# A change to a kernel

A Trainium2 kernel in Tile. Each change is traced through the code before it is run; then its result is given, and at the end why.

## The inputs

From the reference program:

~~~python
kernel_name = 'mk_seq_postln_d1_jaxref_r4_a7640d'
_drawn_inputs = setup_inputs
def setup_inputs(seed: int=0):
    np.random.seed(seed)
    _w = jnp.asarray
    def _L0_attn_setup():
        import jax, jax.numpy as jnp
        import numpy as np
        B, S, D, H = (2, 512, 512, 16)
        HD = D // H
        key = jax.random.key(seed)
        kx, kq, kk, kv, ko = jax.random.split(key, 5)
        scale = 1.0 / np.sqrt(D)
        return {'x': jax.random.normal(kx, (B, S, D), dtype=jnp.float32), 'wq': jax.random.normal(kq, (D, D), dtype=jnp.float32) * scale, 'wk': jax.random.normal(kk, (D, D), dtype=jnp.float32) * scale, 'wv': jax.random.normal(kv, (D, D), dtype=jnp.float32) * scale, 'wo': jax.random.normal(ko, (D, D), dtype=jnp.float32) * scale}
    _L0_attn_in = _L0_attn_setup()
    def _L0_ffn_setup():
        import jax, jax.numpy as jnp
        import numpy as np
        RANK = 64
        SCALING = 1.0 / RANK
        TEMPERATURE = 1.0
        key = jax.random.key(seed)
        k_x, k_a, k_b, k_w = jax.random.split(key, 4)
        B_, S, D = (4, 512, 512)
        E, R, O = (8, RANK, 512)
        x = jax.random.normal(k_x, (B_, S, D), dtype=jnp.float32)
        A = jax.random.normal(k_a, (E, R, D), dtype=jnp.float32) * (1.0 / np.sqrt(D))
        Bw = jax.random.normal(k_b, (E, O, R), dtype=jnp.float32) * 0.02
        Wr = jax.random.normal(k_w, (E, D), dtype=jnp.float32) * (1.0 / np.sqrt(D))
        br = jnp.zeros((E,), dtype=jnp.float32)
        return {'x': x, 'A': A, 'B': Bw, 'Wr': Wr, 'br': br}
    _L0_ffn_in = _L0_ffn_setup()
    _d = {'L0_attn_x': _L0_attn_in['x'], 'L0_attn_wq': _L0_attn_in['wq'], 'L0_attn_wk': _L0_attn_in['wk'], 'L0_attn_wv': _L0_attn_in['wv'], 'L0_attn_wo': _L0_attn_in['wo'], 'L0_ffn_A': _L0_ffn_in['A'], 'L0_ffn_B': _L0_ffn_in['B'], 'L0_ffn_Wr': _L0_ffn_in['Wr'], 'L0_ffn_br': _L0_ffn_in['br']}
    _x0 = _d['L0_attn_x']
    _d['L0_attn_x'] = jax.random.normal(jax.random.fold_in(jax.random.key(seed), 1), (4, 1024, 512), dtype=_x0.dtype)
    del _x0
    return _d
def setup_inputs(seed=0):
    import zlib
    import numpy as np
    out = dict(_drawn_inputs(seed))
    spreads = {'L0_ffn_br': (0.0, 0.8)}
    factors = {'L0_ffn_A': 8.0, 'L0_ffn_B': 8.0, 'L0_ffn_Wr': 8.0}
    for name, (base, spread) in spreads.items():
        noise = np.random.default_rng([zlib.crc32(name.encode()), seed]).standard_normal(out[name].shape)
        drawn = base * np.exp(spread * noise) if base else spread * noise
        out[name] = jnp.asarray(drawn.astype(out[name].dtype))
    for name, factor in factors.items():
        out[name] = (out[name] * factor).astype(out[name].dtype)
    return out
~~~

## The kernel

This version passes the check below. Parts that the changes do not touch are left out, as marked.

~~~python
from contextlib import ExitStack
import concourse.bass as bass
import concourse.tile as tile
from concourse import mybir
from concourse.bass import ts
from concourse.masks import make_identity
from concourse._compat import with_exitstack
F32 = mybir.dt.float32
BF16 = mybir.dt.bfloat16
I32 = mybir.dt.int32
U32 = mybir.dt.uint32
AF = mybir.ActivationFunctionType
ALU = mybir.AluOpType
AX = mybir.AxisListType
PSUM = bass.MemoryType.PSUM
P = 128
HD = 32
GH = P // HD
QC = 256
NP = 3
EPS = 1e-5
def keep_order(tc):
    last = {}
    for i in list(tc.nc.cur_bb.bb.instructions):
        if i.engine in last:
            tc.add_manual_dep(
# ... lines 27 to 29 left out
                reason="program order",
            )
        last[i.engine] = i
@with_exitstack
def attention_then_experts(
    ctx: ExitStack,
    tc: tile.TileContext,
    x: bass.AP,
    xt: bass.AP,
    wq: bass.AP,
    wk: bass.AP,
    wv: bass.AP,
# ... lines 42 to 47 stand in the diff
    rank: int,
):
    nc = tc.nc
    pe, act, dve, pool, sync = nc.tensor, nc.scalar, nc.vector, nc.gpsimd, nc.sync
    B, S, D = x.shape
    E = wr.shape[1]
    C = D // P
    NK = S // P
# ... lines 56 to 68 stand in the diff
    dram = ctx.enter_context(tc.tile_pool(name="dram", bufs=1, space=bass.MemoryType.DRAM))
    psum = ctx.enter_context(tc.tile_pool(name="psum", bufs=1, space=PSUM))
    banks = [psum.tile([P, 512], F32, tag=f"bank{i}", name=f"bank{i}") for i in range(8)]
    turn_of = [0]
    def bank():
        turn_of[0] += 1
# ... lines 75 to 81 stand in the diff
        return t
    wq_sb, load_wq = weight("wq", wq)
    wk_sb, load_wk = weight("wk", wk)
# ... lines 85 to 92 stand in the diff
    pool.tensor_copy(ident_b, ident)
    ones_b = const.tile([P, P], BF16, tag="ones_b", name="ones_b")
    pool.memset(ones_b, 1.0)
    ones = const.tile([P, HD], F32, tag="ones", name="ones")
    pool.memset(ones, 1.0)
    power = const.tile([P, TQ], F32, tag="power", name="power")
    pool.memset(power, -0.5)
    rev = const.tile([P, NT, E], F32, tag="rev", name="rev")
    for e in range(E):
        pool.memset(rev[:, :, e], float(E - e))
    before_f = work.tile([P, P], F32, tag="both", name="before_f")
    pool.memset(before_f, 1.0)
    pool.affine_select(
        out=before_f,
        in_=before_f,
        compare_op=ALU.is_gt,
        fill=0.0,
        base=0,
        pattern=[[1, P]],
        channel_multiplier=-1,
    )
    before = const.tile([P, P], BF16, tag="before", name="before")
    pool.tensor_copy(before, before_f)
    upto = const.tile([P, E, E], F32, tag="upto", name="upto")
    pool.memset(upto, 0.0)
    for e in range(E):
        pool.memset(upto[:, e, : e + 1], 1.0)
    full = const.tile([P, NT], F32, tag="full", name="full")
    for m in range(NT):
        pool.memset(full[:, m : m + 1], float(P * m))
    order = const.tile([P, NX], F32, tag="order", name="order")
    for j in range(NX):
# ... lines 125 to 210 stand in the diff
            r = slice(j * HD, j * HD + NP)
# ... lines 212 to 218 stand in the diff
        for k in range(2):
# ... lines 220 to 231 stand in the diff
        if kp == 0:
            dens[u, c] = work.tile([P, GH * QC], F32, tag="dens", name="dens")
            pool.tensor_add(
                dens[u, c],
# ... lines 236 to 266 stand in the diff
        var = work.tile([P, TQ], F32, tag="var", name="var")
        pool.tensor_scalar_add(var, mv[:, :, 1], EPS)
        rstd = work.tile([P, TQ], F32, tag="rstd", name="rstd")
        pool.tensor_tensor(rstd, var, power, ALU.pow)
        return rstd
    def stats(mv, i, h):
# ... lines 273 to 307 stand in the diff
                ps = bank()
                for c in range(C):
                    pe.transpose(ps[:, ts(c, P)], self.h[TQ * n + i][:, ts(c, P)], ident)
                act.copy(self.hT[:, i], ps.rearrange("p (c q) -> p c q", q=P))
        def logits(self, n):
            if n == 0:
                self.lg = work.tile([P, NT, E], F32, tag="lg", name="lg", bufs=1)
            ps = bank()[:, : TQ * E].rearrange("p (t e) -> p t e", e=E)
            for i in range(TQ):
                for c in range(C):
                    pe.matmul(ps[:, i, :], self.hT[:, i, c, :], wr_sb[:, c, :], start=(c == 0), stop=(c == C - 1))
            dve.tensor_add(self.lg[:, ts(n, TQ), :], ps, br_sb.unsqueeze(1).to_broadcast((P, TQ, E)))
        def weigh_experts(self):
            best = work.tile([P, NT], F32, tag="best", name="best")
            dve.tensor_reduce(best, self.lg, axis=AX.X, op=ALU.max)
            dve.tensor_sub(self.lg, self.lg, best.unsqueeze(2).to_broadcast((P, NT, E)))
            self.ex = work.tile([P, NT, E], F32, tag="ex", name="ex", bufs=1)
            act.activation(self.ex, self.lg, AF.Exp)
        def choose(self):
            every = (P, NT, E)
            pick = work.tile([P, NT, E], F32, tag="pick", name="pick", bufs=1)
            dve.tensor_scalar(pick, self.lg, 0.0, None, ALU.is_equal)
            dve.tensor_mul(pick, pick, rev)
            first = work.tile([P, NT], F32, tag="first", name="first")
            dve.tensor_reduce(first, pick, axis=AX.X, op=ALU.max)
            self.one = work.tile([P, NT + 1, E], BF16, tag="one", name="one", bufs=1)
            dve.tensor_tensor(self.one[:, :NT], pick, first.unsqueeze(2).to_broadcast(every), ALU.is_equal)
            pool.memset(self.one[:, NT], 0.0)
            den = work.tile([P, NT], F32, tag="den", name="den")
            dve.tensor_reduce(den, self.ex, axis=AX.X, op=ALU.add)
            gate = work.tile([P, NT], F32, tag="gate", name="gate")
# ... lines 339 to 354 left out
        def seat(self):
# ... lines 356 to 366 left out
            tiles = work.tile([P, E], F32, tag="tiles", name="tiles")
            dve.tensor_reduce(tiles, wide[:, :E], axis=AX.X, op=ALU.add)
            dve.tensor_mul(wide[:, :E], tiles.unsqueeze(1).to_broadcast((P, E, E)), upto)
            end = work.tile([P, E], F32, tag="end", name="end")
            dve.tensor_reduce(end, wide[:, :E], axis=AX.X, op=ALU.add)
            base = work.tile([P, E], F32, tag="base", name="base")
# ... lines 373 to 376 left out
            slot = work.tile([P, NT], F32, tag="slot", name="slot")
            dve.tensor_reduce(slot, some, axis=AX.X, op=ALU.add)
            self.slot = work.tile([P, NT], U32, tag="slot_i", name="slot_i")
            dve.tensor_copy(self.slot, slot)
            dve.tensor_tensor(
                wide,
                end.unsqueeze(1).to_broadcast((P, NX, E)),
                order.unsqueeze(2).to_broadcast((P, NX, E)),
                ALU.is_le,
            )
            whose = work.tile([P, NX], F32, tag="whose", name="whose")
            dve.tensor_reduce(whose, wide, axis=AX.X, op=ALU.add)
# ... lines 389 to 406 stand in the diff
                self.expert[j] = sync.value_load(self.whose[0:1, j : j + 1], min_val=0, max_val=E - 1)
                self.wa[k, i] = work.tile([P, C, R], F32, tag="wa", name="wa", bufs=4)
                sync.dma_start(self.wa[k, i], wa[bass.ds(self.expert[j], 1)].rearrange("e p c r -> (e p) c r"))
        def load_down(self, k):
            self.wb[k] = work.tile([P, D], F32, tag="wb", name="wb", bufs=2)
            for i in range(2):
                sync.dma_start(
                    self.wb[k][ts(i, R), :],
                    wb[bass.ds(self.expert[2 * k + i], 1)].rearrange("e r d -> (e r) d"),
                )
        def turn_tokens(self, k):
            self.xT[k] = work.tile([P, TQ, C, P], F32, tag="hT", name="xsT")
# ... lines 419 to 423 left out
        def up(self, k):
            ps = bank()
            for c in range(C):
                for i in range(2):
                    pe.matmul(
                        ps[ts(i, R), :P], self.wa[k, i][:, c, :], self.xT[k][:, i, c, :], start=(c == 0), stop=(c == C - 1)
                    )
            self.u[k] = work.tile([P, P], F32, tag="u", name="u")
            act.copy(self.u[k], ps[:, :P])
        def down(self, k):
            tiles = [bank() for _ in range(2)]
            for i, ps in enumerate(tiles):
                pe.matmul(ps, self.u[k][ts(i, R), :], self.wb[k][ts(i, R), :], start=True, stop=True)
            mv = self.y_mv[k] = work.tile([P, TQ, 2], F32, tag="y_mv", name="y_mv")
            for i, ps in enumerate(tiles):
# ... lines 439 to 449 stand in the diff
                    in_=t[:, :D],
                    in_offset=None,
                    bounds_check=B * S - 1,
                    oob_is_err=False,
                )
        def step(self, x):
            if 0 <= x - 1 < NT:
                self.up(x - 1)
            if 0 <= x - 2 < NT:
# ... lines 459 to 583 stand in the diff
):
    import numpy as np
    import concourse.bacc as bacc
    from concourse.bass_utils import run_bass_kernel_spmd
    x, A, Bw, br = (np.asarray(a) for a in (L0_attn_x, L0_ffn_A, L0_ffn_B, L0_ffn_br))
    E, R, D = A.shape
    layouts = {
        "x": x,
        "xt": x.transpose(0, 2, 1),
        "wq": np.asarray(L0_attn_wq).T,
        "wk": np.asarray(L0_attn_wk).T,
        "wv": np.asarray(L0_attn_wv).T,
# ... lines 596 to 601 stand in the diff
    nc = bacc.Bacc("TRN2", target_bir_lowering=False, num_devices=1)
    arrays, args = {}, []
    for name, a in layouts.items():
        a = np.ascontiguousarray(a)
        arrays[f"in_{name}"] = a
        args.append(nc.dram_tensor(f"in_{name}", a.shape, mybir.dt.from_np(a.dtype), kind="ExternalInput").ap())
    args.append(nc.dram_tensor("out_0", x.shape, F32, kind="ExternalOutput").ap())
    with tile.TileContext(nc) as tc:
        attention_then_experts(tc, *args, R)
    r = run_bass_kernel_spmd(nc, [arrays], core_ids=[0])
    return r.results[0]["out_0"]
~~~

## The check

Each version is built for the chip and then run in the instruction-level simulator with its race detector on. The run must end, and the outputs must be finite and agree with the reference within bounds. A version can fail by a data race, a semaphore race, a deadlock, NaN or inf, wrong values, a read of memory that it has not written, or a refusal by the build. The simulator fills memory that was never written with NaN and refuses most reads of bytes that still belong to an earlier tile. Tile gives a tile its slot at its first write; tiles of one tag take their slots in the order in which the code first writes them, while other ready work may be reordered; a deadlock over slots is found when the kernel is built. The race detector takes semaphore waits and drains, with what follows from them, as order. Queue order serves between TensorE's matmuls and transposes, except in the row-tile case below; on another engine it does not order a compute instruction's write after an earlier compute instruction's read, whatever the distance. It also counts as data races, when nothing orders them, two engines on one PSUM bank and 32-partition quadrant, reads included; two matmuls from different row tiles of one tiling mode into one bank and quadrant; and two Pool instructions in which different Q7 cores both read or both write the same 16 partitions, the cores being counted from each operand's start partition. A wait on an engine's compute instruction covers its earlier compute instructions. Most reads of SBUF or PSUM bytes last written under another tensor's name are refused, padding included.

## Change 1, to the kernel above

~~~diff
--- before.py
+++ after.py
@@ -42,6 +42,7 @@
     wo: bass.AP,
     wa: bass.AP,
     wb: bass.AP,
+    wu: bass.AP,
     wr: bass.AP,
     br: bass.AP,
     out: bass.AP,
@@ -56,13 +57,16 @@
     NQ = S // QC
     TQ = QC // P
     NS = 2 * NK
+    KP = NK // 2
     HT = NK // 2
+    TS = 2 * HT
+    H2 = D // 2
     R = rank
     NT = S // P
     NX = 2 * NT
     W = D + 2
     NOWHERE = 1 << 20
-    assert P == 2 * R and NT + E - 1 <= NX and NS == NQ * NK // 2
+    assert P == 2 * R and NT + E - 1 <= NX and NS == NQ * KP == 2 * TS and E * R == D
     scaling = 1.0 / rank
     const = ctx.enter_context(tc.tile_pool(name="const", bufs=1))
     work = ctx.enter_context(tc.tile_pool(name="work", bufs=2))
@@ -75,7 +79,8 @@
         return banks[(turn_of[0] - 1) % len(banks)]
     def weight(name, src):
         w = const.tile([P, C, src.shape[1]], F32, tag=name, name=name)
-        return w, lambda eng: eng.dma_start(w, src.rearrange("(c p) o -> p c o", p=P))
+        rows = src.rearrange("(c p) o -> p c o", p=P)
+        return w, lambda eng, cols: eng.dma_start(w[:, :, cols], rows[:, :, cols])
     def load_xt(b, n):
         t = work.tile([P, C, QC], F32, tag="xT", name="xT", bufs=3)
         sync.dma_start(t, xt[b].rearrange("(c p) s -> p c s", p=P)[:, :, ts(n, QC)])
@@ -85,8 +90,13 @@
     wv_sb, load_wv = weight("wv", wv)
     wo_sb, load_wo = weight("wo", wo)
     wr_sb, load_wr = weight("wr", wr)
-    load_wq(sync)
-    load_wk(act)
+    load_wq(sync, slice(0, P))
+    load_wk(act, slice(0, P))
+    first_xt = [load_xt(0, n) for n in range(2)]
+    load_wv(act, slice(0, H2))
+    load_wq(sync, slice(P, D))
+    load_wk(act, slice(P, D))
+    load_wv(act, slice(H2, D))
     ident = const.tile([P, P], F32, tag="ident", name="ident")
     make_identity(nc, ident)
     ident_b = const.tile([P, P], BF16, tag="ident_b", name="ident_b")
@@ -125,86 +135,103 @@
         pool.memset(order[:, j : j + 1], float(j))
     place_of = const.tile([P, B * NT], I32, tag="place_of", name="place_of")
     pool.iota(place_of, pattern=[[P, B * NT]], base=0, channel_multiplier=1)
-    nothing = work.tile([P, W], F32, tag="h", name="nothing", bufs=NT)
+    nothing = const.tile([P, W], F32, tag="nothing", name="nothing")
     pool.memset(nothing, 0.0)
     pool.memset(nothing[:, D + 1 :].bitcast(I32), NOWHERE)
-    sorted_x = [dram.tile([NX * P, W], F32, tag=f"sorted{b}", name=f"sorted{b}") for b in range(B)]
+    sorted_x = [dram.tile([NX * P, W], F32, tag=f"sorted{b}", name=f"sorted{b}") for b in range(B - 1)]
     spread_m = [const.tile([P, HT, GH, HD], BF16, tag=f"sm{i}", name=f"sm{i}") for i in range(2)]
     for t in spread_m:
         pool.memset(t, 0.0)
-    load_wv(nc.gpsimd)
-    load_wo(nc.gpsimd)
-    load_wr(nc.gpsimd)
+    expand_f = work.tile([E, E, R], F32, tag="dens", name="expand_f")
+    pool.memset(expand_f, 0.0)
+    pool.affine_select(
+        out=expand_f,
+        in_=expand_f,
+        compare_op=ALU.not_equal,
+        fill=1.0,
+        base=0,
+        pattern=[[-1, E], [0, R]],
+        channel_multiplier=1,
+    )
+    expand = const.tile([E, E * R], BF16, tag="expand", name="expand")
+    pool.tensor_copy(expand, expand_f.rearrange("e i r -> e (i r)"))
+    load_wo(nc.gpsimd, slice(0, D))
+    load_wr(nc.gpsimd, slice(0, E))
     br_sb = const.tile([P, E], F32, tag="br", name="br_sb")
     nc.gpsimd.dma_start(br_sb, br.to_broadcast((P, E)))
     def split(n, parts, name):
         pool.tensor_copy(parts[0], n)
         r = n
         for i in range(1, NP):
-            rest = work.tile(list(n.shape), F32, tag=name, name=name, bufs=4)
+            rest = work.tile(list(n.shape), F32, tag=name, name=name, bufs=2)
             pool.tensor_tensor(rest, r, parts[i - 1], ALU.subtract)
             pool.tensor_copy(parts[i], rest)
             r = rest
     units = [(b, g) for b in range(B) for g in range(C)]
-    qk, vS, mT, aT, top, probs, dens = {}, {}, {}, {}, {}, {}, {}
-    def project_qk(u, n):
-        b, g = units[u]
-        s = {}
-        def load():
-            s["x"] = load_xt(b, n)
-        def run():
-            if n == 0:
-                qk[u] = work.tile([P, 2, S], F32, tag="qk", name="qk", bufs=3)
-            ps = bank()
-            for i, w in enumerate((wq_sb, wk_sb)):
-                for c in range(C):
-                    pe.matmul(
-                        ps[:, ts(i, QC)], w[:, c, ts(g, P)], s["x"][:, c, :], start=(c == 0), stop=(c == C - 1)
-                    )
-            act.copy(qk[u][:, :, ts(n, QC)], ps.rearrange("p (i q) -> p i q", q=QC))
-        return load, run
-    def project_v(b, n):
-        s = {}
-        def load():
-            s["x"] = load_xt(b, n)
-        def row(t):
-            def f():
-                if n == 0 and t == 0:
-                    vS[b] = [work.tile([P, NK, D // 2], F32, tag="v", name="v", bufs=3) for _ in range(2)]
-                ps = bank()
-                for c in range(C):
-                    pe.matmul(ps, s["x"][:, c, ts(t, P)], wv_sb[:, c, :], start=(c == 0), stop=(c == C - 1))
-                for i in range(2):
-                    act.copy(vS[b][i][:, n * TQ + t, :], ps[:, ts(i, D // 2)])
-            return f
-        return [(load if t == 0 else None, row(t)) for t in range(TQ)]
-    def scores(u, s):
-        t, n = divmod(s, 2)
-        if s == 0:
-            top[u] = work.tile([P, NK, GH, 2], F32, tag="top", name="top")
+    U = len(units)
+    LAST = U - C
+    maxima = [(u, t, n) for u in range(LAST) for t in range(NK) for n in range(2)]
+    maxima += [(LAST + g, TQ * c + t, n) for c in range(NQ) for g in range(C) for t in range(TQ) for n in range(2)]
+    weights = [(u, c, kp) for u in range(LAST) for c in range(NQ) for kp in range(KP)]
+    weights += [(LAST + g, c, kp) for c in range(NQ) for g in range(C) for kp in range(KP)]
+    qT, kT, vS, mT, aT, top, probs, dens = {}, {}, {}, {}, {}, {}, {}, {}
+    class Load:
+        def __init__(self, b, n):
+            self.b, self.n, self.x = b, n, None
+        def __call__(self):
+            self.x = load_xt(self.b, self.n)
+    def project_q(u, x):
+        ps = bank()[:, :QC]
+        for c in range(C):
+            pe.matmul(ps, wq_sb[:, c, ts(units[u][1], P)], x.x[:, c, :], start=(c == 0), stop=(c == C - 1))
+        qT[u, x.n] = work.tile([P, QC], F32, tag="q", name="q", bufs=3 * NQ)
+        act.copy(qT[u, x.n], ps)
+    def project_k(u, x):
+        if x.n == 0:
+            kT[u] = work.tile([P, S], F32, tag="k", name="k", bufs=5)
+        ps = bank()[:, :QC]
+        for c in range(C):
+            pe.matmul(ps, wk_sb[:, c, ts(units[u][1], P)], x.x[:, c, :], start=(c == 0), stop=(c == C - 1))
+        act.copy(kT[u][:, ts(x.n, QC)], ps)
+    def project_v(h, x, t):
+        if x.n == 0 and t == 0:
+            vS[x.b, h] = work.tile([P, NK, H2], F32, tag="v", name="v", bufs=3)
+        ps = bank()[:, :H2]
+        for c in range(C):
+            pe.matmul(ps, x.x[:, c, ts(t, P)], wv_sb[:, c, ts(h, H2)], start=(c == 0), stop=(c == C - 1))
+        act.copy(vS[x.b, h][:, x.n * TQ + t, :], ps)
+    def scores(s):
+        u, t, n = maxima[s]
+        i, here = divmod(s, TS)
+        if here == 0:
+            top[i] = work.tile([P, HT, GH, 2], F32, tag="top", name="top")
         tiles = [bank() for _ in range(GH)]
+        q = qT[u, t // TQ]
         for j, ps in enumerate(tiles):
             r = slice(j * HD, (j + 1) * HD)
-            pe.matmul(ps, qk[u][r, 0, ts(t, P)], qk[u][r, 1, ts(n, 512)], start=True, stop=True)
+            pe.matmul(ps, q[r, ts(t % TQ, P)], kT[u][r, ts(n, 512)], start=True, stop=True)
         for j, ps in enumerate(tiles):
-            dve.tensor_reduce(top[u][:, t, j, n : n + 1], ps, axis=AX.X, op=ALU.max, negate=True)
-        if s % (NS // 2) == NS // 2 - 1:
-            h = s // (NS // 2)
+            dve.tensor_reduce(top[i][:, here // 2, j, n : n + 1], ps, axis=AX.X, op=ALU.max, negate=True)
+        if here == TS - 1:
             m = work.tile([P, HT, GH], F32, tag="m", name="m")
-            parts = [spread_m[h][:, :, :, i] for i in range(NP)]
-            dve.tensor_reduce(m, top[u][:, ts(h, HT), :, :], axis=AX.X, op=ALU.min)
+            parts = [spread_m[i % 2][:, :, :, p] for p in range(NP)]
+            dve.tensor_reduce(m, top[i], axis=AX.X, op=ALU.min)
             split(m, parts, "mrest")
-    def turn_m(u, h):
+    def turn_m(i):
         ps = bank()
         for t in range(HT):
             pe.matmul(
-                ps[:, ts(t, P)], spread_m[h][:, t, :, :].rearrange("p j i -> p (j i)"), ident_b, start=True, stop=True
+                ps[:, ts(t, P)],
+                spread_m[i % 2][:, t, :, :].rearrange("p j i -> p (j i)"),
+                ident_b,
+                start=True,
+                stop=True,
             )
-        mT[u, h] = work.tile([P, HT * P], BF16, tag="mT", name="mT", bufs=3)
-        act.copy(mT[u, h], ps)
-    def weigh(u, s):
-        c, kp = divmod(s, NK // 2)
-        h, off = divmod(c * QC, HT * P)
+        mT[i] = work.tile([P, HT * P], BF16, tag="mT", name="mT", bufs=3)
+        act.copy(mT[i], ps)
+    def weigh(s):
+        u, c, kp = weights[s]
+        m = mT[s // TS][:, ts(s % TS // KP, QC)]
         tiles = [bank() for _ in range(GH)]
         rows = [slice(j * HD, (j + 1) * HD) for j in range(GH)]
         for j, ps in enumerate(tiles):
@@ -212,7 +239,7 @@
             pe.matmul(
                 ps.rearrange("p (k q) -> p k q", q=QC),
                 ones_b[r, :],
-                mT[u, h][r, off : off + QC].unsqueeze(1).to_broadcast((NP, 2, QC)),
+                m[r, :].unsqueeze(1).to_broadcast((NP, 2, QC)),
                 start=True,
                 stop=False,
             )
@@ -220,12 +247,12 @@
             for r, ps in zip(rows, tiles):
                 pe.matmul(
                     ps[:, ts(k, QC)],
-                    qk[u][r, 1, ts(2 * kp + k, P)],
-                    qk[u][r, 0, ts(c, QC)],
+                    kT[u][r, ts(2 * kp + k, P)],
+                    qT[u, c][r, :],
                     start=False,
                     stop=(k == 1),
                 )
-        pr = work.tile([P, 2, GH, QC], F32, tag="probs", name="probs", bufs=5)
+        pr = work.tile([P, 2, GH, QC], F32, tag="probs", name="probs", bufs=KP)
         probs[u, c, kp] = pr
         for j, ps in enumerate(tiles):
             act.activation(pr[:, :, j, :], ps.rearrange("p (k q) -> p k q", q=QC), AF.Exp)
@@ -236,31 +263,51 @@
                 pr[:, 0].rearrange("p j q -> p (j q)"),
                 pr[:, 1].rearrange("p j q -> p (j q)"),
             )
-        else:
+        elif 2 * kp < added(u):
             for k in range(2):
                 pool.tensor_add(dens[u, c], dens[u, c], pr[:, k].rearrange("p j q -> p (j q)"))
+    def added(u):
+        return NK if 0 < units[u][0] < B - 1 else NK - 2
+    def sum_up(ps, tiles):
+        for i, w in enumerate(tiles):
+            for j in range(GH):
+                pe.matmul(
+                    ps[j * HD : (j + 1) * HD, :], ones, w[:, j, :], start=(i == 0), stop=(i == len(tiles) - 1)
+                )
     def combine(u, c):
         b, g = units[u]
         ps = bank()
-        v = vS[b][g // 2]
+        v = vS[b, g // 2]
         for k in range(NK):
             for j in range(GH):
                 col = (g % 2) * P + j * HD
                 pe.matmul(
-                    ps[j * HD : (j + 1) * HD, 0:QC],
+                    ps[j * HD : (j + 1) * HD, :QC],
                     v[:, k, col : col + HD],
                     probs[u, c, k // 2][:, k % 2, j, :],
                     start=(k == 0),
                     stop=(k == NK - 1),
                 )
-        for j in range(GH):
-            pe.matmul(
-                ps[j * HD : (j + 1) * HD, QC : 2 * QC], ones, dens[u, c][:, ts(j, QC)], start=True, stop=True
-            )
         both = work.tile([P, 2 * QC], F32, tag="both", name="both")
+        if added(u) == NK:
+            act.copy(both[:, :QC], ps[:, :QC])
+            return both
+        sum_up(
+            ps[:, QC:],
+            [probs[u, c, k // 2][:, k % 2] for k in range(added(u), NK)]
+            + [dens[u, c].rearrange("p (j q) -> p j q", q=QC)],
+        )
         act.copy(both, ps)
+        divide(u, c, both)
+    def settle(u, c, both):
+        ps = bank()[:, :QC]
+        sum_up(ps, [dens[u, c].rearrange("p (j q) -> p j q", q=QC)])
+        act.copy(both[:, QC:], ps)
+        divide(u, c, both)
+    def divide(u, c, both):
+        b, g = units[u]
         dve.reciprocal(both[:, QC:], both[:, QC:])
-        aT[b, g, c] = work.tile([P, QC], F32, tag="aT", name="aT", bufs=17)
+        aT[b, g, c] = work.tile([P, QC], F32, tag="aT", name="aT", bufs=16)
         dve.tensor_mul(aT[b, g, c], both[:, :QC], both[:, QC:])
     out_rows = out.rearrange("b s d -> (b s) d")
     def finish_stats(mv):
@@ -273,35 +320,46 @@
         st = work.tile([P, 6], F32, tag="st", name="st")
         dve.bn_stats(st, h)
         dve.bn_aggr(mv[:, i, :], st)
-    def apply(h, mv, rstd, i):
-        dve.tensor_scalar(h, h, mv[:, i, 0:1], rstd[:, i : i + 1], ALU.subtract, ALU.mult)
+    def center(mv, rstd):
+        n = work.tile([P, TQ], F32, tag="shift", name="shift")
+        dve.scalar_tensor_tensor(n, mv[:, :, 0], -1.0, rstd, ALU.mult, ALU.mult)
+        return n
+    def apply(h, shift, rstd, i):
+        act.activation(h, h, AF.Identity, bias=shift[:, i : i + 1], scale=rstd[:, i : i + 1])
+    def add_projection(b, n, i, half, h):
+        ps = bank()[:, :H2]
+        for c in range(C):
+            pe.matmul(
+                ps, aT[b, c, n][:, ts(i, P)], wo_sb[:, c, ts(half, H2)], start=(c == 0), stop=(c == C - 1)
+            )
+        h = h[:, ts(half, H2)]
+        dve.tensor_add(h, ps, h)
     class After:
         def __init__(self, b):
             self.b = b
             self.h, self.mv, self.rstd = {}, {}, {}
             self.x, self.xT, self.wa, self.wb, self.u, self.expert = {}, {}, {}, {}, {}, {}
-            self.y_mv = {}
+            self.y_mv, self.y_rstd, self.scatters, self.steps = {}, {}, [], []
         def load(self, n):
             for t in (TQ * n, TQ * n + 1):
                 h = self.h[t] = work.tile([P, W], F32, tag="h", name="h", bufs=NT)
                 sync.dma_start(h[:, :D], x[self.b, ts(t, P), :])
                 col = self.b * NT + t
                 pool.tensor_copy(h[:, D + 1 :].bitcast(I32), place_of[:, col : col + 1])
-        def project(self, t):
+        def project(self, t, half):
             n, i = divmod(t, TQ)
-            ps = bank()
-            for c in range(C):
-                pe.matmul(ps, aT[self.b, c, n][:, ts(i, P)], wo_sb[:, c, :], start=(c == 0), stop=(c == C - 1))
-            h = self.h[t][:, :D]
-            dve.tensor_add(h, ps, h)
+            add_projection(self.b, n, i, half, self.h[t])
+            if half == 0:
+                return
             if i == 0:
                 self.mv[n] = work.tile([P, TQ, 2], F32, tag="mv", name="mv")
-            stats(self.mv[n], i, h)
+            stats(self.mv[n], i, self.h[t][:, :D])
             if i == TQ - 1:
                 self.rstd[n] = finish_stats(self.mv[n])
         def norm(self, n):
+            shift = center(self.mv[n], self.rstd[n])
             for i in range(TQ):
-                apply(self.h[TQ * n + i][:, :D], self.mv[n], self.rstd[n], i)
+                apply(self.h[TQ * n + i][:, :D], shift, self.rstd[n], i)
         def turn(self, n):
             self.hT = work.tile([P, TQ, C, P], F32, tag="hT", name="hT")
             for i in range(TQ):
@@ -389,18 +447,28 @@
             self.whose = work.tile([P, NX], I32, tag="whose_i", name="whose_i")
             dve.tensor_scalar(self.whose, whose, float(E - 1), None, ALU.min)
         def scatter(self, t):
-            pool.indirect_dma_start(
+            i = pool.indirect_dma_start(
                 out=sorted_x[self.b],
                 out_offset=bass.IndirectOffsetOnAxis(ap=self.slot[:, t : t + 1], axis=0),
                 in_=self.h.pop(t),
                 in_offset=None,
                 bounds_check=NX * P - 1,
                 oob_is_err=False,
-            )
+            ).ins
+            for other in self.scatters:
+                tc.declare_no_dep(i, other, reason="other rows")
+            self.scatters.append(i)
         def load_tokens(self, k):
             for i in range(2):
                 self.x[k, i] = work.tile([P, W], F32, tag="h", name="x", bufs=NT)
-                sync.dma_start(self.x[k, i], sorted_x[self.b][ts(2 * k + i, P), :])
+                load = sync.dma_start(self.x[k, i], sorted_x[self.b][ts(2 * k + i, P), :]).ins
+                for other in self.scatters:
+                    tc.add_manual_dep(
+                        load,
+                        other.name,
+                        mybir.DependencyInfo(mybir.DependencyClass.Sync, mybir.DependencyReason.DATA),
+                        reason="any row",
+                    )
         def load_up(self, k):
             for i in range(2):
                 j = 2 * k + i
@@ -439,11 +507,12 @@
                 t = self.x[k, i]
                 dve.scalar_tensor_tensor(t[:, :D], ps, t[:, D : D + 1], t[:, :D], ALU.mult, ALU.add)
                 stats(mv, i, t[:, :D])
+            self.y_rstd[k] = finish_stats(mv)
         def finish(self, k):
-            rstd = finish_stats(self.y_mv[k])
+            shift = center(self.y_mv[k], self.y_rstd[k])
             for i in range(2):
                 t = self.x[k, i]
-                apply(t[:, :D], self.y_mv[k], rstd, i)
+                apply(t[:, :D], shift, self.y_rstd[k], i)
                 pool.indirect_dma_start(
                     out=out_rows,
                     out_offset=bass.IndirectOffsetOnAxis(ap=t[:, D + 1 :].bitcast(U32), axis=0),
@@ -459,125 +528,320 @@
                 self.down(x - 2)
             if x < NT:
                 self.turn_tokens(x)
-    steps = [(u, s) for u in range(-1, len(units)) for s in range(NS)]
-    fill = {at: [] for at in range(len(steps) + NS)}
-    small = {at: [] for at in range(len(steps) + 8 * NS)}
-    early = {at: [] for at in range(len(steps) + NS)}
-    def at(u, s):
-        return (u + 1) * NS + s
-    def put(where, load, run):
-        fill[where].append(run)
-        if load:
-            early[max(where - 2, 0)].append(load)
-    free = {u: [] for u in range(-1, len(units) + 1)}
-    for u in range(-1, len(units)):
-        slots = list(range(NS))
-        if u >= 0:
-            for c in range(NQ):
-                where = at(u, (c + 1) * (NS // NQ))
-                fill.setdefault(where, []).append(lambda u=u, c=c: combine(u, c))
-            slots = [s for s in slots if s % (NS // NQ)]
-        if u == -1:
-            others = [p for n in range(NQ) for p in project_v(0, n)]
-            others += [project_qk(1, n) for n in range(NQ)]
-            for i, (load, run) in enumerate(others):
-                put(at(-1, (i * NS) // len(others)), load, run)
-            continue
-        b, g = units[u]
+    places = {}
+    class Last:
+        def __init__(self, n):
+            self.n = n
+            self.h = [places["h"][:, (TQ * n + i) % C, :] for i in range(TQ)]
+        def load(self):
+            for i in range(TQ):
+                sync.dma_start(self.h[i], x[B - 1, ts(TQ * self.n + i, P), :])
+        def add(self, mv, i):
+            stats(mv, i, self.h[i])
+            if i == TQ - 1:
+                self.rstd = finish_stats(mv)
+        def project(self, i, half):
+            add_projection(B - 1, self.n, i, half, self.h[i])
+            if half == 0:
+                return
+            if i == 0:
+                self.mv = work.tile([P, TQ, 2], F32, tag="mv", name="mv")
+            self.add(self.mv, i)
+        def norm(self):
+            shift = center(self.mv, self.rstd)
+            for i in range(TQ):
+                apply(self.h[i], shift, self.rstd, i)
+        def turn(self):
+            self.hT = work.tile([P, C, QC], F32, tag="xT", name="lT", bufs=3)
+            for i in range(TQ):
+                ps = bank()
+                for c in range(C):
+                    pe.transpose(ps[:, ts(c, P)], self.h[i][:, ts(c, P)], ident)
+                act.copy(self.hT[:, :, ts(i, P)], ps.rearrange("p (c q) -> p c q", q=P))
+        def logits(self):
+            ps = bank()[:, : TQ * E].rearrange("p (t e) -> p t e", e=E)
+            for i in range(TQ):
+                for c in range(C):
+                    pe.matmul(
+                        ps[:, i, :], self.hT[:, c, ts(i, P)], wr_sb[:, c, :], start=(c == 0), stop=(c == C - 1)
+                    )
+            every = (P, TQ, E)
+            lg = self.lg = work.tile([P, TQ, E], F32, tag="lg2", name="lg2", bufs=1)
+            dve.tensor_add(lg, ps, br_sb.unsqueeze(1).to_broadcast(every))
+            best = work.tile([P, TQ], F32, tag="best2", name="best2", bufs=1)
+            dve.tensor_reduce(best, lg, axis=AX.X, op=ALU.max)
+            dve.tensor_sub(lg, lg, best.unsqueeze(2).to_broadcast(every))
+            self.ex = work.tile([P, TQ, E], F32, tag="ex2", name="ex2", bufs=1)
+            act.activation(self.ex, lg, AF.Exp)
+        def choose(self):
+            every = (P, TQ, E)
+            pick = work.tile([P, TQ, E], F32, tag="pick2", name="pick2", bufs=1)
+            dve.tensor_scalar(pick, self.lg, 0.0, None, ALU.is_equal)
+            dve.tensor_mul(pick, pick, rev[:, :TQ])
+            first = work.tile([P, TQ], F32, tag="first2", name="first2", bufs=1)
+            dve.tensor_reduce(first, pick, axis=AX.X, op=ALU.max)
+            self.one = work.tile([P, TQ, E], BF16, tag="one2", name="one2", bufs=1)
+            dve.tensor_tensor(self.one, pick, first.unsqueeze(2).to_broadcast(every), ALU.is_equal)
+            den = work.tile([P, TQ], F32, tag="den2", name="den2", bufs=1)
+            dve.tensor_reduce(den, self.ex, axis=AX.X, op=ALU.add)
+            self.gate = work.tile([P, TQ], F32, tag="gate2", name="gate2")
+            dve.reciprocal(self.gate, den)
+            dve.tensor_scalar_mul(self.gate, self.gate, scaling)
+        def turn_one(self):
+            ps = bank()
+            for i in range(TQ):
+                pe.matmul(ps[:E, ts(i, P)], self.one[:, i, :], ident_b, start=True, stop=True)
+            self.oT = work.tile([E, QC], BF16, tag="oT", name="oT", bufs=1)
+            act.copy(self.oT, ps[:E, :QC])
+        def up(self, k):
+            if k == 0:
+                self.u = work.tile([P, C, QC], F32, tag="xT", name="lu", bufs=3)
+            ps = bank()[:, :QC]
+            for c in range(C):
+                pe.matmul(ps, places["wu"][:, c, ts(k, P)], self.hT[:, c, :], start=(c == 0), stop=(c == C - 1))
+            act.copy(self.u[:, k, :], ps)
+        def mask(self):
+            for k in range(0, C, 2):
+                ps = bank()
+                for i in range(2):
+                    pe.matmul(ps[:, ts(i, QC)], expand[:, ts(k + i, P)], self.oT, start=True, stop=True)
+                u = self.u[:, k : k + 2, :]
+                dve.tensor_mul(u, ps.rearrange("p (i q) -> p i q", q=QC), u)
+        def down(self, i, half):
+            ps = bank()[:, :H2]
+            for k in range(C):
+                pe.matmul(
+                    ps, self.u[:, k, ts(i, P)], places["wd"][:, k, ts(half, H2)], start=(k == 0), stop=(k == C - 1)
+                )
+            h = self.h[i][:, ts(half, H2)]
+            dve.scalar_tensor_tensor(h, ps, self.gate[:, i : i + 1], h, ALU.mult, ALU.add)
+            if half == 0:
+                return
+            if i == 0:
+                self.mv = work.tile([P, TQ, 2], F32, tag="y_mv", name="y_mv2")
+            self.add(self.mv, i)
+        def finish(self):
+            self.norm()
+            for i in range(TQ):
+                sync.dma_start(out[B - 1, ts(TQ * self.n + i, P), :], self.h[i])
+    N = len(weights) + NS
+    COST_S, COST_T, COST_AV = 4 * 512, 512 + 4 * 512, 4 * NK * QC
+    HALF = 4 * C * QC
+    SHORTEST = 8800
+    pieces, loads = [], {}
+    base = [0] * (N + 8 * NS)
+    small = {i: [] for i in range(len(base))}
+    early = {i: [] for i in range(len(base))}
+    busy = set()
+    class Piece:
+        def __init__(self, run, cost, first, last, after=(), load=None, then=(), kind=""):
+            self.run, self.cost, self.first, self.last, self.kind = run, cost, first, last, kind
+            self.after, self.load, self.then, self.step = after, load, then, None
+            pieces.append(self)
+        def ready(self, i):
+            return self.first <= i and all(p.step is not None and p.step + gap <= i for p, gap in self.after)
+    def later(i, cost, f, *args):
+        base[i] += cost
+        small[i].append(lambda: f(*args))
+    def start_of(u):
+        return NS * (u + 1)
+    for i in range(len(weights)):
+        base[i] += COST_S
+        base[i + NS] += COST_T
+        u, c, kp = weights[i]
+        if kp == KP - 1:
+            base[i + NS] += COST_AV
+            busy.add(i + NS)
+    summed = {}
+    for i, (u, c, kp) in enumerate(weights):
+        if kp == KP - 1 and added(u) == NK:
+            later(i + NS + 2, 1024, lambda u=u, c=c: settle(u, c, summed.pop((u, c))))
+    for i in range(len(weights) // TS):
+        later(TS * i + TS + 2, 512, turn_m, i)
+    for u in range(1, LAST):
         for n in range(NQ):
-            if u + 2 < len(units):
-                put(at(u, 4 * n + 1), *project_qk(u + 2, n))
-        slots = [s for s in slots if s % 4 != 1]
-        if g >= C // 2 and b + 1 < B:
-            vs = [p for n in range(NQ) for p in project_v(b + 1, n)]
-            mine = vs[(g - C // 2) * NK // 2 : (g - C // 2 + 1) * NK // 2]
-            for i, p in enumerate(mine):
-                put(at(u, 4 * i + 2), *p)
-            slots = [s for s in slots if s % 4 != 2]
-        free[u] = slots
-    def place(r, places):
-        def soon(where, f, *args):
-            small[where].append(lambda: f(*args))
-        for t, where in enumerate(places[:NT]):
-            fill[where].append(lambda t=t: r.project(t))
+            x_in = Load(units[u][0], n)
+            first = max(start_of(u - 3) + KP * (n + 1), 0)
+            for f in (project_q, project_k):
+                Piece(lambda f=f, u=u, x_in=x_in: f(u, x_in), HALF, first, start_of(u - 1) - 1, load=x_in)
+    for gs in ((0, 1), (2,), (3,)):
+        for n in range(NQ):
+            x_in = Load(B - 1, n)
+            for g in gs:
+                u = LAST + g
+                first = max(start_of(LAST - 3) + KP * (g + 1), start_of(LAST - 4 + g))
+                last = start_of(LAST - 1) + KP * g - 1
+                for f in (project_q, project_k) if n == 0 else (project_k,):
+                    Piece(lambda f=f, u=u, x_in=x_in: f(u, x_in), HALF, first, last, load=x_in, kind="k")
+    for n in range(1, NQ):
+        for pair in ((0, 1), (2, 3)):
+            x_in = Load(B - 1, n)
+            first = start_of(LAST - 3 + n) + KP * (pair[1] + 1)
+            last = start_of(LAST - 1) + NS * n + KP * pair[0] - 1
+            if n == NQ - 1:
+                last = min(last, start_of(LAST) + NS + 2)
+            for g in pair:
+                Piece(lambda g=g, x_in=x_in: project_q(LAST + g, x_in), HALF, first, last, load=x_in)
+    for b in range(B):
+        for h in range(2):
+            for n in range(NQ):
+                x_in = Load(b, n)
+                first = max(start_of(C * (b - 1)) + 2 * NS * h, 0)
+                last = start_of(C * b) + KP - 2 + (2 * NS * h if b < B - 1 else 2 * KP * h)
+                for t in range(TQ):
+                    run = lambda h=h, x_in=x_in, t=t: project_v(h, x_in, t)
+                    Piece(run, HALF, first, last, load=x_in, kind="v")
+    rest = [After(b) for b in range(B - 1)]
+    for b, r in enumerate(rest):
+        end = start_of(C * b + C)
+        for i in range(4):
+            part = sorted_x[b].rearrange("(i j p) w -> i p j w", p=P, i=4)[i]
+            early[start_of(b * C + i) + 6].append(
+                lambda part=part: sync.dma_start(part, nothing.unsqueeze(1).to_broadcast((P, NX // 4, W)))
+            )
+        p = None
+        for t in range(NT):
             n, i = divmod(t, TQ)
-            if i == 0:
-                early[where - 3].append(lambda n=n: r.load(n))
-            else:
-                soon(where + 1, r.norm, n)
-                soon(where + 2, r.turn, n)
-                soon(where + 3, r.logits, n)
-        where += 3
-        soon(where, r.weigh_experts)
-        soon(where + 1, r.choose)
-        soon(where + 2, r.count)
-        soon(where + 2, r.seat)
-        for t in range(NT):
-            soon(where + 3 + t // 2, r.scatter, t)
-        places = [i for i in places if where + 11 < i and (i < where + 14 or i % 4 == 3)]
-        assert len(places) == NT + 2
-        for k, at in enumerate(places):
-            fill[at].append(lambda k=k: r.step(k))
-            if k < NT:
-                early[at - 2].append(lambda k=k: r.load_tokens(k))
-                early[at].append(lambda k=k: r.load_up(k))
-                early[places[k + 1]].append(lambda k=k: r.load_down(k))
-                soon(places[k + 2] + 1, r.finish, k)
-    for b in range(1, B):
-        place(After(b - 1), [at(u, s) for u in range(b * C, (b + 1) * C) for s in free[u]])
+            for half in range(2):
+                then = []
+                if i == TQ - 1 and half == 1:
+                    then = [(1, 0, r.norm, n), (2, 2200, r.turn, n), (3, 2400, r.logits, n)]
+                    if n == NQ - 1:
+                        then += [(3, 0, r.weigh_experts), (4, 0, r.choose), (6, 600, r.count), (6, 0, r.seat)]
+                        then += [(7 + k // 4, 0, r.scatter, k) for k in range(NT)]
+                p = Piece(
+                    lambda r=r, t=t, half=half: r.project(t, half),
+                    HALF,
+                    end - NS + KP * (n + 1) + 2,
+                    end - NS + KP * (n + 1) + 8,
+                    after=[(p, 0)] if p else (),
+                    load=loads.setdefault((b, n), lambda r=r, n=n: r.load(n)),
+                    then=then,
+                )
+        for k in range(NT + 2):
+            p = Piece(
+                lambda r=r, k=k: r.step(k),
+                3 * 2200,
+                end + 16 + 2 * k,
+                end + 22 + (5 * k) // 2,
+                after=[(p, 2 if k else 12)],
+                then=[(1, 0, r.finish, k - 2)] if k >= 2 else [],
+            )
+            r.steps.append(p)
+    last = {}
+    def on_last(n, f, *args):
+        def run():
+            if n not in last:
+                last[n] = Last(n)
+            getattr(last[n], f)(*args)
+        return run
     for n in range(NQ):
-        load, run = project_qk(0, n)
-        load()
-        run()
-    for t in sorted_x:
-        sync.dma_start(t.rearrange("(j p) w -> p j w", p=P), nothing.unsqueeze(1).to_broadcast((P, NX, W)))
-    for i, (u, s) in enumerate(steps):
-        for f in early.get(i, []):
+        a = start_of(LAST) + NS * n + NS - 1
+        p, ups, downs = None, [], []
+        for i in range(TQ):
+            for half in range(2):
+                then = []
+                if i == TQ - 1 and half == 1:
+                    then = [(1, 0, on_last(n, "norm")), (2, 2200, on_last(n, "turn")), (3, 2400, on_last(n, "logits"))]
+                    then += [(4, 0, on_last(n, "choose")), (5, 300, on_last(n, "turn_one"))]
+                p = Piece(
+                    on_last(n, "project", i, half),
+                    HALF,
+                    a + 3,
+                    a + 8,
+                    after=[(p, 0)] if p else (),
+                    load=loads.setdefault((B - 1, n), on_last(n, "load")),
+                    then=then,
+                )
+        for k in range(C):
+            ups.append(Piece(on_last(n, "up", k), HALF, a + 8, a + 12, after=[(p, 3)]))
+        q = Piece(on_last(n, "mask"), 1024, a + 10, a + 14, after=[(p, 6)] + [(o, 1) for o in ups])
+        for i in range(TQ):
+            for half in range(2):
+                done = i == TQ - 1 and half == 1
+                then = [(1, 0, on_last(n, "finish"))] if done else []
+                Piece(on_last(n, "down", i, half), HALF, a + 12, a + 18, after=[(q, 1)], then=then)
+    for i in range(len(base)):
+        todo = [p for p in pieces if p.step is None]
+        if not todo:
+            break
+        def levels(when):
+            total, room, seen, j = 0, 0, 0, i
+            of = sorted(todo, key=when)
+            for p, after in zip(of, of[1:] + [None]):
+                total += p.cost
+                end = N if after is None else min(when(after), N)
+                while j < end:
+                    if j not in busy:
+                        room, seen = room + base[j], seen + 1
+                    j += 1
+                if seen and (after is None or when(after) > when(p)):
+                    yield when(after) if after else N, (total + room) / seen
+        supply = list(levels(lambda p: p.first))
+        level = SHORTEST
+        for step, l in levels(lambda p: p.last + 1):
+            level = max(level, min([l] + [most for when, most in supply if when <= step]))
+        length = base[i]
+        while True:
+            able = [p for p in todo if p.step is None and p.ready(i)]
+            begun = {p.load for p in pieces if p.step is not None and isinstance(p.load, Load)}
+            p = min(able, key=lambda p: (p.last > i, p.load not in begun, p.last), default=None)
+            if p is None or (p.last > i and (i in busy or length + p.cost / 2 > level)):
+                break
+            assert p.last >= i or i >= N, (i, p.last)
+            p.step = i
+            length += p.cost
+            for gap, cost, f, *args in p.then:
+                later(i + gap, cost, f, *args)
+    fill = {i: [p for p in pieces if p.step == i] for i in range(len(base))}
+    spans = {}
+    for p in pieces:
+        if p.load:
+            f, l = spans.get(p.load, (p.step, p.step))
+            spans[p.load] = min(f, p.step), max(l, p.step)
+    before_this = [-1, -1, -1]
+    for load, (f, l) in sorted(spans.items(), key=lambda e: e[1]):
+        where = max(f - 3, 0)
+        if isinstance(load, Load):
+            where = max(where, before_this[-3] + 1)
+            assert where <= f
+            before_this.append(max(l, before_this[-1]))
+        early[where].append(load)
+    for r in rest:
+        for k in range(NT):
+            early[r.steps[k].step - 2].append(lambda r=r, k=k: r.load_tokens(k))
+            early[r.steps[k].step].append(lambda r=r, k=k: r.load_up(k))
+            early[r.steps[k + 1].step].append(lambda r=r, k=k: r.load_down(k))
+    def take(name, pool_, tag, bufs, src=None):
+        t = places[name] = pool_.tile([P, C, D], F32, tag=tag, name=name, bufs=bufs)
+        if src is not None:
+            sync.dma_start(t, src.rearrange("(c p) o -> p c o", p=P))
+    last_k, last_v = (1 + max(p.step for p in pieces if p.kind == kind) for kind in "kv")
+    early[last_k].append(lambda: take("wu", const, "wk", 1, wu))
+    early[last_v].insert(0, lambda: take("h", const, "wv", 1))
+    early[start_of(LAST)].append(lambda: take("wd", work, "v", 3, wb.rearrange("e r d -> (e r) d")))
+    x_in = [Load(0, n) for n in range(NQ)]
+    for n in range(NQ):
+        if n < len(first_xt):
+            x_in[n].x = first_xt[n]
+        else:
+            x_in[n]()
+        project_q(0, x_in[n])
+        project_k(0, x_in[n])
+    for i in range(len(base)):
+        for f in early[i]:
             f()
-        if u >= 0:
-            weigh(u, s)
-        if u + 1 < len(units):
-            scores(u + 1, s)
-        for h in range(2):
-            if u + 1 < len(units) and s == h * (NS // 2) + NS // 2 - 1:
-                small.setdefault(i + 3, []).insert(0, lambda u=u, h=h: turn_m(u + 1, h))
-        for f in small.get(i, []):
+        if NS <= i < N:
+            weigh(i - NS)
+        if i < len(maxima):
+            scores(i)
+        if i in busy:
+            u, c, _ = weights[i - NS]
+            summed[u, c] = combine(u, c)
+        for f in small[i]:
             f()
-        for f in fill.get(i, []):
-            f()
-    for f in small.get(len(steps), []) + fill.get(len(steps), []):
-        f()
-    r = After(B - 1)
-    for n in range(NQ):
-        r.load(n)
-    for n in range(NQ + 3):
-        if n < NQ:
-            for i in range(TQ):
-                r.project(TQ * n + i)
-        for f, k in ((r.logits, n - 3), (r.turn, n - 2), (r.norm, n - 1)):
-            if 0 <= k < NQ:
-                f(k)
-    r.weigh_experts()
-    r.choose()
-    r.count()
-    r.seat()
-    for t in range(NT):
-        r.scatter(t)
-    for k in range(3):
-        r.load_tokens(k)
-    for k in range(2):
-        r.load_up(k)
-        r.load_down(k)
-    for k in range(NT + 2):
-        r.step(k)
-        if k >= 2:
-            r.finish(k - 2)
-            if k + 1 < NT:
-                r.load_tokens(k + 1)
-        if 0 < k and k + 1 < NT:
-            r.load_up(k + 1)
-        if 1 < k and k < NT:
-            r.load_down(k)
+        for p in fill[i]:
+            p.run()
     keep_order(tc)
 def kernel(
     L0_attn_x, L0_attn_wq, L0_attn_wk, L0_attn_wv, L0_attn_wo, L0_ffn_A, L0_ffn_B, L0_ffn_Wr, L0_ffn_br
@@ -596,6 +860,7 @@
         "wo": np.asarray(L0_attn_wo).T,
         "wa": A.transpose(0, 2, 1).reshape(E, D // P, P, R).transpose(0, 2, 1, 3),
         "wb": Bw.transpose(0, 2, 1),
+        "wu": A.transpose(2, 0, 1).reshape(D, E * R),
         "wr": np.asarray(L0_ffn_Wr).T,
         "br": br.reshape(1, E),
     }
~~~

### Trace

Step 1, the hunks in order.
- `wu` argument. Constants, of which KP, TS and H2 are new: B=4, S=1024, D=512, C=4, NK=8, NQ=4, TQ=2, NS=16, KP=4, HT=4, TS=8, H2=256, R=64, E=8, NT=8, NX=16, W=514.
- Weight loads by column slices; `first_xt` loads two xT tiles early.
- `nothing` moves to const; `sorted_x` for three batches; `expand` is built in tag "dens"; mrest bufs 4 to 2.
- `qk` becomes tags "q" (12) and "k" (5); v is written by halves; `scores` and `weigh` are indexed by a global step, `turn_m` by a block of TS=8 steps; probs 5 to 4.
- `dens` may omit the last two k tiles, summed by `sum_up`; `settle`/`divide`; aT 17 to 16.
- `center` plus an ACT Identity `apply`; half projections.
- `declare_no_dep` between scatters; manual deps on token loads; `y_rstd` moves into `down`.
- `Last`: batch 3 dense, reusing tags wk, wv, v, xT.
- A build-time piece scheduler, then the emission loop.

Step 2, index agreement. `maxima[s]` for u<12 gives t=s%16//2, so block i of 8 covers t 0..3 or 4..7, meaning c pair (0,1) or (2,3). `weights` has four entries per c, and `ts(s % TS // KP, QC)` takes half 0 or 1. For the last batch, both lists advance four entries per (c,g), so one block holds two heads groups, 256 queries each. `q = qT[u, t // TQ]` gives c. They agree at s=0, 100 and 255.

Step 3, mT and spread. `turn_m(i)` runs at 8i+10, after `split` at 8i+7; the first use is `weigh(8i)` at step 8i+16 and the last at 8i+23. mT[i+3] is written at 8i+34, so three slots do. The same spread tile is rewritten at 8i+23, after its read. Each `split` makes two rests, and bufs=2 holds both.

Step 4, could probs with four slots block? The fourth `weigh` and `combine` share step i, and `combine` is emitted before the next `weigh`. With `added(u)`=6, Pool adds kp 1 and 2, and `sum_up` adds k=6,7 from probs inside `combine`. With `added`=8, `settle` needs only dens and runs two steps later; the dens tile two allocations on comes at five steps. `both` is likewise held two steps against a period of four. `both[:, QC:]` is written by `settle` before `reciprocal` reads it.

Step 5, PSUM flags. In `combine` the value groups stop before `sum_up` starts in the other half of the bank, so clearing has_written harms nothing. `sum_up` groups j occupy separate quadrants. `weigh` keeps the same row tile j per bank. `turn_one` has two complete groups; `mask` uses one row tile of K=8. Reads are by one tracked engine each.

Step 6, q and k slots. kT[u] may start at start_of(u-3)+4, where u-3..u are live: four. For the last batch, starts are start_of(9)+4, +8, start_of(10), start_of(11); at start_of(9)+8 the live set is 9..13, five, and at start_of(11) it is 11..15, five. For q, qT[u,n] starts at start_of(u-3)+4(n+1), after the last weigh of qT[u-3,n] at +4n+3: twelve. Last batch at start_of(11)+8: 2 of unit 11, 8 of n=0,1, 2 new: twelve. At start_of(12)+8: two freed, ten plus two. The counts close exactly.

Step 7, are creators first? `kT[u]` and `vS[b,h]` are made at n=0. Equal keys in `min` fall to list order, and n=0 is listed first and is never eligible later than other n. V for b=0,h=0 must end by 18 and the first combine is at 19; for b=3,h=1 by start_of(12)+10 against +11.

Step 8, aT with 16. Project n of batch b is due by end-16+4n+12; aT[b+1] at c=n is allocated from end+4n+3. For n=3: end+8 against end+15. Projects begin at end-16+4n+6, after `settle` or `combine` (+5 at most).

Step 9, reused weights. `wu` takes tag wk after the last kind "k" piece; ordinary K pieces end by start_of(10)-1, and g=3 pieces begin at start_of(11), so no wk read follows. `h` takes wv by start_of(12)+11; the first `Last.load` is at start_of(12)+15 or later. `wd` takes a v slot at start_of(12); vS[2,1] is last read at start_of(12)-1. Shapes are 8192 bytes each. `Last(n+2)` shares rows with n: n finishes by a+19, the new load is from a+32.

Step 10, xT for lT and lu. The Q pieces of n=3 end by start_of(12)+18 through the `min`, those of n=2 are due by start_of(12)+23 at the latest, and the first `turn` is at +20 or later. Two tiles per n, 16 steps apart, fit three slots. y_mv is shared: y_mv2 may live several steps while `After.down` takes the other slot and frees it one step later. Slots come from a free pool, so this closes. rstd has at most two live tiles.

Step 11, deadlines. Project at a+8 at latest allows up at a+11, mask at a+14, down at a+15; the asserts hold. `turn` (+2), `logits` (+3), `turn_one` (+5) precede up (+3, after small) and mask (+6). Steps of `After`: project end+8, +12 is end+20, due end+22.

Step 12, h slots. x[k] is loaded at steps[k]-2, at least steps[k-2]+2, and `finish(k-4)` runs at steps[k-2]+1. Scatters are emitted by +8 and the first load at +10 or later.

Step 13, scatters with no dependence. Slots are distinct rows. Scatter 0 waits for the fills on Pool and the later ones issue behind that wait. Each load gets a Sync edge to all eight scatters, which answers the Trainium skill's "DMA: Bandwidth & Descriptors" statement that DMAs on one queue are unordered. Whether the checker takes footprints or real rows is not shown.

Step 14, `Last` arithmetic. `wu` columns are e*R+r, `expand` row e is one on those columns, `wd` rows are (e r). The gate carries `scaling`. `center` gives -mean*rstd; ACT computes scale*in+bias with SBUF pointers, as "ScalarE: Activation LUTs" allows.

Step 15, space in bytes, 32-byte rounding. const 40256; xT 12288, h 16640, both 4096, q 12288, k 20480, v 24576, top/m/mrest 512, mT 3072, probs 32768, dens 8192, aT 16384, hT 8192, wa 4096, wb 4096, u 1024: 208960. Printed small tiles: 320+64+928+384+192+256 and 896 for `Last`: 3040. Total 212000 against about 208 KiB. `counts` (288) and `wide` (512) are made in omitted lines: single-buffered they bring the total to 212800, about the limit; double-buffered they overrun by about 800. Those lines are left out, and the usable limit is only approximate, so this stays open.

Step 16, weighing. Slots, order, values and operands all close. The open matters are the space margin (H) and the scatter overlap (B). The riskiest new access is the token load behind unordered scatters, closed by `tc.add_manual_dep(load, other.name, ...)`. The forecast is a pass, with space as the chief doubt.

Verdict before the run: it passes the check (chance of passing: 76 in 100).

### Result

The version passed the check. It also gave the right result on a Trainium2 chip.

## Why change 1 passed

A near version deadlocked:

~~~text
DeadlockException: Deadlock detected!
Tile k_10121 (needed by I-10126, InstTensorCopy from kernel.py::195) is waiting for a slot of tag 'k' (without tag= or offset=, a tile's tag is its name) of pool 'work' (bufs=5); all of that tag's slots are held by k_6788, k_7937, k_8592, k_8638, k_9737.
Tile xT_10176 (needed by I-10177, InstDMACopy from kernel.py::86) is waiting for a slot of tag 'xT' (without tag= or offset=, a tile's tag is its name) of pool 'work' (bufs=3); all of that tag's slots are held by xT_10031, xT_10132, xT_10134.
If the tiles on a line above must be live at the same time, raise bufs= for their tag or give some of them another tag.
[cut]
~~~

From that version to this one:

~~~diff
--- before.py
+++ after.py
@@ -670,8 +670,6 @@
             for g in gs:
                 u = LAST + g
-                first = start_of(LAST - 3) if g < 3 else start_of(LAST - 2)
-                if g == 2:
-                    first = start_of(LAST - 3) + NS // 2
-                last = start_of(LAST - 2) + NS + KP * g - 1
+                first = max(start_of(LAST - 3) + KP * (g + 1), start_of(LAST - 4 + g))
+                last = start_of(LAST - 1) + KP * g - 1
                 for f in (project_q, project_k) if n == 0 else (project_k,):
                     Piece(lambda f=f, u=u, x_in=x_in: f(u, x_in), HALF, first, last, load=x_in, kind="k")
~~~

The place that decided between the two versions is tag "k", with `bufs=5`. ACT's program order is fixed by `keep_order`, so a copy into a sixth live key tile would wait for readers whose own progress needs later ACT work.

The line that prevents this is `first = max(start_of(LAST - 3) + KP * (g + 1), start_of(LAST - 4 + g))`. With LAST=12 the earliest starts are start_of(9)+4, start_of(9)+8, start_of(10) and start_of(11). The live sets at the last three are units 9..13, 10..14 and 11..15, five each. For u below LAST, unit u's last `weigh` is at start_of(u+1)-1, so the tiles of units 14 and 15 come just after those of units 9 and 10 are released; unit 13 takes the fifth slot.

The near version allowed g=2 at start_of(9)+8, where units 9..13 could still be live, and g=3 at start_of(10), where units 10..14 could be. Its message shows five k slots held and a TensorCopy waiting for a sixth. The close pair k_8592 and k_8638, followed by k_9737, suggests that units 10..14 held the slots and unit 15 waited; the message does not name units, so this is likely only. The xT line is likely a consequence, since loads wait for projections stuck behind that copy. The deciding rule, slots released only after their last reader under fixed order, comes from the code and the message.

The trace in hindsight. The real risk was closed at step 6, which counted the k starts and found five live tiles at start_of(9)+8 and at start_of(11); start_of(10) also gives five. The byte sums of step 15 recount to 212000 against about 208 KiB. That step rested on left-out lines for `counts` and `wide`; the result settles that the allocation fits. Step 13 left open how the checker treats the undeclared scatter overlap; the pass settles that it raised no race there, and the right chip output shows no harm in that run.

To carry over. When a change moves the earliest step at which a tile of a fully used tag is first written, count the live tiles at each such step against `bufs`, using the last reader's step, because with fixed program order one tile too many deadlocks the build when the readers that would free a slot need work that stands behind the waiting write.
